# Vector-engine slot schedule: where the first-iteration gated product, weighted sum and state update are issued for each tile

A Trainium2 kernel in raw Bass, reviewed for correctness before it was run.

## The reference

~~~python
import numpy as np
import jax
import jax.numpy as jnp
def _softmax(x, axis=-1):
    return jax.nn.softmax(x, axis=axis)
def _gelu(x):
    return jax.nn.gelu(x, approximate=True)
def _silu(x):
    return jax.nn.silu(x)
def _sigmoid(x):
    return jax.nn.sigmoid(x)
def _layernorm(x, axis=-1, eps=1e-05):
    m = jnp.mean(x, axis=axis, keepdims=True)
    v = jnp.var(x, axis=axis, keepdims=True)
    return (x - m) / jnp.sqrt(v + eps)
def _scatter_add(tgt, idx, src, axis=0):
    return tgt.at[idx].add(src)
def _segment_sum(src, seg, n):
    return jax.ops.segment_sum(src, seg, n)
kernel_name = 'mk_audio_tower_d1_tok_audfeat1024_r4_b6c59b'
def setup_inputs(seed: int=0):
    np.random.seed(seed)
    _w = jnp.asarray
    def _rec_inputs():
        import jax
        import jax.numpy as jnp
        _rk = jax.random.key(seed)
        x = 0.00021031 + 1.00007 * jax.random.normal(jax.random.fold_in(_rk, 1), (8, 750, 256), jnp.float32)
        return x
    x = _rec_inputs()
    def _L0_tok_setup():
        import jax, jax.numpy as jnp
        import numpy as np
        DIM = 256
        SEGMENT_SIZE = 256
        DILATION_RATE = 2
        key = jax.random.key(seed)
        x = jax.random.normal(key, (4, 2048, DIM), dtype=jnp.float32)
        return {'x': x}
    _L0_tok_all = _L0_tok_setup()
    _L0_tok_in = {k: v for k, v in _L0_tok_all.items() if k in ()}
    del _L0_tok_all
    def _L0_attn_setup():
        import jax, jax.numpy as jnp
        import numpy as np
        DIM = 256
        def _circ_conv(x, key):
            D = x.shape[-1]
            return jnp.fft.irfft(jnp.fft.rfft(x, axis=-1) * jnp.fft.rfft(key), n=D, axis=-1)
        def _circ_corr(x, key):
            D = x.shape[-1]
            return jnp.fft.irfft(jnp.fft.rfft(x, axis=-1) * jnp.conj(jnp.fft.rfft(key)), n=D, axis=-1)
        key = jax.random.key(seed)
        k0, k1, k2 = jax.random.split(key, 3)
        B, T, D = (4, 512, DIM)
        x = jax.random.normal(k0, (B, T, D), dtype=jnp.float32)
        bind_key = jax.random.normal(k1, (D,), dtype=jnp.float32) * 0.02
        unbind_key = jax.random.normal(k2, (D,), dtype=jnp.float32) * 0.02
        gate = jnp.ones((1,), dtype=jnp.float32)
        decay = jnp.asarray(0.9, dtype=jnp.float32)
        return {'x': x, 'bind_key': bind_key, 'unbind_key': unbind_key, 'gate': gate, 'decay': decay}
    _L0_attn_all = _L0_attn_setup()
    _L0_attn_in = {k: v for k, v in _L0_attn_all.items() if k in ('bind_key', 'unbind_key', 'gate', 'decay')}
    del _L0_attn_all
    def _L0_ffn_setup():
        import jax, jax.numpy as jnp
        import numpy as np
        B, N, D = (4, 1024, 256)
        E, K, H, ITERS = (8, 2, 64, 2)
        DT = 0.1
        C = 2 * D
        def _gelu(x):
            return jax.nn.gelu(x, approximate=False)
        def _inl(ctrl, xs, vs, mu):
            a, b, g = jnp.split(ctrl, 3, axis=-1)
            v_next = jax.nn.sigmoid(a) * vs - jax.nn.softplus(b) * (xs - mu)
            x_next = xs + DT * jax.nn.sigmoid(g) * v_next
            return (x_next, v_next)
        def _experts(ctx, idx, w1, b1, w2, b2):
            out = jnp.zeros((ctx.shape[0], w2.shape[2]), ctx.dtype)
            for e in range(E):
                h = _gelu(ctx @ w1[e] + b1[e])
                o = h @ w2[e] + b2[e]
                out = out + jnp.where((idx == e)[:, None], o, jnp.float32(0))
            return out
        def _forward(x, integration_weight, mu, router_w1, router_b1, router_w2, router_b2, halt_w1, halt_b1, halt_w2, halt_b2, expert_w1, expert_b1, expert_w2, expert_b2, shared_w1, shared_b1, shared_w2, shared_b2, shared_weight, refine_w1, refine_b1, refine_w2, refine_b2):
            b, n, d = x.shape
            xf = x.reshape(b * n, d)
            logits = _gelu(xf @ router_w1 + router_b1) @ router_w2 + router_b2
            probs = jax.nn.softmax(logits, axis=-1)
            topk_p, topk_i = jax.lax.top_k(probs, K)
            topk_p = topk_p / jnp.sum(topk_p, axis=-1, keepdims=True)
            flat_idx = topk_i.reshape(-1)
            flat_w = topk_p.reshape(-1, 1)
            v = jnp.zeros_like(xf)
            integrated = xf
            for _ in range(ITERS):
                ctx = jnp.concatenate([integrated, v], axis=-1)
                shared_ctrl = _gelu(ctx @ shared_w1 + shared_b1) @ shared_w2 + shared_b2
                x_sh, v_sh = _inl(shared_ctrl, integrated, v, mu)
                sw = jax.nn.sigmoid(shared_weight)
                ctx_e = jnp.repeat(ctx, K, axis=0)
                x_e = jnp.repeat(integrated, K, axis=0)
                v_e = jnp.repeat(v, K, axis=0)
                ctrl = _experts(ctx_e, flat_idx, expert_w1, expert_b1, expert_w2, expert_b2)
                x_r, v_r = _inl(ctrl, x_e, v_e, mu)
                x_r = (x_r * flat_w).reshape(-1, K, d).sum(axis=1)
                v_r = (v_r * flat_w).reshape(-1, K, d).sum(axis=1)
                x_next = sw * x_sh + (1.0 - sw) * x_r
                v_next = sw * v_sh + (1.0 - sw) * v_r
                halt = jax.nn.sigmoid(_gelu(integrated @ halt_w1 + halt_b1) @ halt_w2 + halt_b2)
                integrated = integrated + halt * (x_next - integrated)
                v = v + halt * (v_next - v)
            refined = _gelu(integrated @ refine_w1 + refine_b1) @ refine_w2 + refine_b2
            out = xf + integration_weight * refined
            return out.reshape(b, n, d)
        key = jax.random.key(seed)
        ks = jax.random.split(key, 12)
        rn = lambda k, s, sc=0.02: jax.random.normal(k, s, dtype=jnp.float32) * sc
        z = lambda s: jnp.zeros(s, jnp.float32)
        return {'x': jax.random.normal(ks[0], (B, N, D), dtype=jnp.float32), 'integration_weight': jnp.full((D,), 0.5, jnp.float32), 'mu': z((D,)), 'router_w1': rn(ks[1], (D, D // 4)), 'router_b1': z((D // 4,)), 'router_w2': rn(ks[2], (D // 4, E)), 'router_b2': z((E,)), 'halt_w1': rn(ks[3], (D, D // 4)), 'halt_b1': z((D // 4,)), 'halt_w2': rn(ks[4], (D // 4, 1)), 'halt_b2': z((1,)), 'expert_w1': rn(ks[5], (E, C, H)), 'expert_b1': z((E, H)), 'expert_w2': rn(ks[6], (E, H, 3 * D)), 'expert_b2': z((E, 3 * D)), 'shared_w1': rn(ks[7], (C, H)), 'shared_b1': z((H,)), 'shared_w2': rn(ks[8], (H, 3 * D)), 'shared_b2': z((3 * D,)), 'shared_weight': jnp.float32(0.5), 'refine_w1': rn(ks[9], (D, 2 * D)), 'refine_b1': z((2 * D,)), 'refine_w2': rn(ks[10], (2 * D, D)), 'refine_b2': z((D,))}
    _L0_ffn_all = _L0_ffn_setup()
    _L0_ffn_in = {k: v for k, v in _L0_ffn_all.items() if k in ('integration_weight', 'mu', 'router_w1', 'router_b1', 'router_w2', 'router_b2', 'halt_w1', 'halt_b1', 'halt_w2', 'halt_b2', 'expert_w1', 'expert_b1', 'expert_w2', 'expert_b2', 'shared_w1', 'shared_b1', 'shared_w2', 'shared_b2', 'shared_weight', 'refine_w1', 'refine_b1', 'refine_w2', 'refine_b2')}
    del _L0_ffn_all
    return {'x': x, 'L0_attn_bind_key': _L0_attn_in['bind_key'], 'L0_attn_unbind_key': _L0_attn_in['unbind_key'], 'L0_attn_gate': _L0_attn_in['gate'], 'L0_attn_decay': _L0_attn_in['decay'], 'L0_ffn_integration_weight': _L0_ffn_in['integration_weight'], 'L0_ffn_mu': _L0_ffn_in['mu'], 'L0_ffn_router_w1': _L0_ffn_in['router_w1'], 'L0_ffn_router_b1': _L0_ffn_in['router_b1'], 'L0_ffn_router_w2': _L0_ffn_in['router_w2'], 'L0_ffn_router_b2': _L0_ffn_in['router_b2'], 'L0_ffn_halt_w1': _L0_ffn_in['halt_w1'], 'L0_ffn_halt_b1': _L0_ffn_in['halt_b1'], 'L0_ffn_halt_w2': _L0_ffn_in['halt_w2'], 'L0_ffn_halt_b2': _L0_ffn_in['halt_b2'], 'L0_ffn_expert_w1': _L0_ffn_in['expert_w1'], 'L0_ffn_expert_b1': _L0_ffn_in['expert_b1'], 'L0_ffn_expert_w2': _L0_ffn_in['expert_w2'], 'L0_ffn_expert_b2': _L0_ffn_in['expert_b2'], 'L0_ffn_shared_w1': _L0_ffn_in['shared_w1'], 'L0_ffn_shared_b1': _L0_ffn_in['shared_b1'], 'L0_ffn_shared_w2': _L0_ffn_in['shared_w2'], 'L0_ffn_shared_b2': _L0_ffn_in['shared_b2'], 'L0_ffn_shared_weight': _L0_ffn_in['shared_weight'], 'L0_ffn_refine_w1': _L0_ffn_in['refine_w1'], 'L0_ffn_refine_b1': _L0_ffn_in['refine_b1'], 'L0_ffn_refine_w2': _L0_ffn_in['refine_w2'], 'L0_ffn_refine_b2': _L0_ffn_in['refine_b2']}
def reference(x, L0_attn_bind_key, L0_attn_unbind_key, L0_attn_gate, L0_attn_decay, L0_ffn_integration_weight, L0_ffn_mu, L0_ffn_router_w1, L0_ffn_router_b1, L0_ffn_router_w2, L0_ffn_router_b2, L0_ffn_halt_w1, L0_ffn_halt_b1, L0_ffn_halt_w2, L0_ffn_halt_b2, L0_ffn_expert_w1, L0_ffn_expert_b1, L0_ffn_expert_w2, L0_ffn_expert_b2, L0_ffn_shared_w1, L0_ffn_shared_b1, L0_ffn_shared_w2, L0_ffn_shared_b2, L0_ffn_shared_weight, L0_ffn_refine_w1, L0_ffn_refine_b1, L0_ffn_refine_w2, L0_ffn_refine_b2):
    import jax
    import jax.numpy as jnp
    def _L0_tok_ref(x):
        import jax, jax.numpy as jnp
        import numpy as np
        DIM = 256
        SEGMENT_SIZE = 256
        DILATION_RATE = 2
        B, S, D = x.shape
        pad = -S % SEGMENT_SIZE
        x = jnp.pad(x, ((0, 0), (0, pad), (0, 0)))
        x = x.reshape(B, -1, SEGMENT_SIZE, D)
        x = x[:, :, ::DILATION_RATE, :]
        q = k = v = x
        scale = 1.0 / jnp.sqrt(jnp.asarray(D, dtype=x.dtype))
        scores = jnp.einsum('bsqd,bskd->bsqk', q, k) * scale
        probs = jax.nn.softmax(scores, axis=-1)
        attn = jnp.einsum('bsqk,bskd->bsqd', probs, v)
        return attn.reshape(B, -1, D)
    def _L0_attn_ref(x, bind_key, unbind_key, gate, decay):
        import jax, jax.numpy as jnp
        import numpy as np
        DIM = 256
        def _circ_conv(x, key):
            D = x.shape[-1]
            return jnp.fft.irfft(jnp.fft.rfft(x, axis=-1) * jnp.fft.rfft(key), n=D, axis=-1)
        def _circ_corr(x, key):
            D = x.shape[-1]
            return jnp.fft.irfft(jnp.fft.rfft(x, axis=-1) * jnp.conj(jnp.fft.rfft(key)), n=D, axis=-1)
        B, T, D = x.shape
        bound = _circ_conv(x, bind_key)
        d = jax.nn.sigmoid(decay)
        pos = jnp.arange(T, dtype=x.dtype)
        diff = pos[:, None] - pos[None, :]
        causal = diff >= 0
        decay_matrix = jnp.where(causal, d ** jnp.maximum(diff, 0.0), 0.0)
        hologram = jnp.einsum('ts,bsd->btd', decay_matrix, bound)
        retrieved = _circ_corr(hologram, unbind_key)
        return x + gate * retrieved
    def _L0_ffn_ref(x, integration_weight, mu, router_w1, router_b1, router_w2, router_b2, halt_w1, halt_b1, halt_w2, halt_b2, expert_w1, expert_b1, expert_w2, expert_b2, shared_w1, shared_b1, shared_w2, shared_b2, shared_weight, refine_w1, refine_b1, refine_w2, refine_b2):
        import jax, jax.numpy as jnp
        import numpy as np
        B, N, D = (4, 1024, 256)
        E, K, H, ITERS = (8, 2, 64, 2)
        DT = 0.1
        C = 2 * D
        def _gelu(x):
            return jax.nn.gelu(x, approximate=False)
        def _inl(ctrl, xs, vs, mu):
            a, b, g = jnp.split(ctrl, 3, axis=-1)
            v_next = jax.nn.sigmoid(a) * vs - jax.nn.softplus(b) * (xs - mu)
            x_next = xs + DT * jax.nn.sigmoid(g) * v_next
            return (x_next, v_next)
        def _experts(ctx, idx, w1, b1, w2, b2):
            out = jnp.zeros((ctx.shape[0], w2.shape[2]), ctx.dtype)
            for e in range(E):
                h = _gelu(ctx @ w1[e] + b1[e])
                o = h @ w2[e] + b2[e]
                out = out + jnp.where((idx == e)[:, None], o, jnp.float32(0))
            return out
        def _forward(x, integration_weight, mu, router_w1, router_b1, router_w2, router_b2, halt_w1, halt_b1, halt_w2, halt_b2, expert_w1, expert_b1, expert_w2, expert_b2, shared_w1, shared_b1, shared_w2, shared_b2, shared_weight, refine_w1, refine_b1, refine_w2, refine_b2):
            b, n, d = x.shape
            xf = x.reshape(b * n, d)
            logits = _gelu(xf @ router_w1 + router_b1) @ router_w2 + router_b2
            probs = jax.nn.softmax(logits, axis=-1)
            topk_p, topk_i = jax.lax.top_k(probs, K)
            topk_p = topk_p / jnp.sum(topk_p, axis=-1, keepdims=True)
            flat_idx = topk_i.reshape(-1)
            flat_w = topk_p.reshape(-1, 1)
            v = jnp.zeros_like(xf)
            integrated = xf
            for _ in range(ITERS):
                ctx = jnp.concatenate([integrated, v], axis=-1)
                shared_ctrl = _gelu(ctx @ shared_w1 + shared_b1) @ shared_w2 + shared_b2
                x_sh, v_sh = _inl(shared_ctrl, integrated, v, mu)
                sw = jax.nn.sigmoid(shared_weight)
                ctx_e = jnp.repeat(ctx, K, axis=0)
                x_e = jnp.repeat(integrated, K, axis=0)
                v_e = jnp.repeat(v, K, axis=0)
                ctrl = _experts(ctx_e, flat_idx, expert_w1, expert_b1, expert_w2, expert_b2)
                x_r, v_r = _inl(ctrl, x_e, v_e, mu)
                x_r = (x_r * flat_w).reshape(-1, K, d).sum(axis=1)
                v_r = (v_r * flat_w).reshape(-1, K, d).sum(axis=1)
                x_next = sw * x_sh + (1.0 - sw) * x_r
                v_next = sw * v_sh + (1.0 - sw) * v_r
                halt = jax.nn.sigmoid(_gelu(integrated @ halt_w1 + halt_b1) @ halt_w2 + halt_b2)
                integrated = integrated + halt * (x_next - integrated)
                v = v + halt * (v_next - v)
            refined = _gelu(integrated @ refine_w1 + refine_b1) @ refine_w2 + refine_b2
            out = xf + integration_weight * refined
            return out.reshape(b, n, d)
        return _forward(x, integration_weight, mu, router_w1, router_b1, router_w2, router_b2, halt_w1, halt_b1, halt_w2, halt_b2, expert_w1, expert_b1, expert_w2, expert_b2, shared_w1, shared_b1, shared_w2, shared_b2, shared_weight, refine_w1, refine_b1, refine_w2, refine_b2)
    h = _L0_tok_ref(x)
    h = h + _L0_attn_ref(_layernorm(h, axis=-1), L0_attn_bind_key, L0_attn_unbind_key, L0_attn_gate, L0_attn_decay)
    h = h + _L0_ffn_ref(_layernorm(h, axis=-1), L0_ffn_integration_weight, L0_ffn_mu, L0_ffn_router_w1, L0_ffn_router_b1, L0_ffn_router_w2, L0_ffn_router_b2, L0_ffn_halt_w1, L0_ffn_halt_b1, L0_ffn_halt_w2, L0_ffn_halt_b2, L0_ffn_expert_w1, L0_ffn_expert_b1, L0_ffn_expert_w2, L0_ffn_expert_b2, L0_ffn_shared_w1, L0_ffn_shared_b1, L0_ffn_shared_w2, L0_ffn_shared_b2, L0_ffn_shared_weight, L0_ffn_refine_w1, L0_ffn_refine_b1, L0_ffn_refine_w2, L0_ffn_refine_b2)
    return h
_drawn_inputs = setup_inputs
def setup_inputs(seed=0):
    import zlib
    import numpy as np
    out = dict(_drawn_inputs(seed))
    spreads = {'L0_ffn_integration_weight': (0.5, 0.6),
     'L0_ffn_mu': (0.0, 0.8),
     'L0_ffn_router_b1': (0.0, 2.0),
     'L0_ffn_router_b2': (0.0, 2.0),
     'L0_ffn_halt_b1': (0.0, 2.0),
     'L0_ffn_expert_b1': (0.0, 2.0),
     'L0_ffn_expert_b2': (0.0, 2.0),
     'L0_ffn_shared_b1': (0.0, 2.0),
     'L0_ffn_shared_b2': (0.0, 2.0),
     'L0_ffn_refine_b1': (0.0, 0.8),
     'L0_ffn_refine_b2': (0.0, 0.465)}
    factors = {'L0_ffn_router_w1': 35.096,
     'L0_ffn_router_w2': 25.572,
     'L0_ffn_halt_w1': 8.0,
     'L0_ffn_halt_w2': 8.0,
     'L0_ffn_expert_w1': 29.189,
     'L0_ffn_expert_w2': 25.077,
     'L0_ffn_shared_w1': 8.0,
     'L0_ffn_shared_w2': 8.0,
     'L0_ffn_refine_w1': 4.414,
     'L0_ffn_refine_w2': 4.101}
    for name, (base, spread) in spreads.items():
        noise = np.random.default_rng([zlib.crc32(name.encode()), seed]).standard_normal(out[name].shape)
        drawn = base * np.exp(spread * noise) if base else spread * noise
        out[name] = jnp.asarray(drawn.astype(out[name].dtype))
    for name, factor in factors.items():
        out[name] = (out[name] * factor).astype(out[name].dtype)
    return out
~~~

## The kernel before

This version passed the check below.

Parts that the change does not touch are left out, as marked.

~~~python
import concourse.bass as bass
from concourse import mybir
from contextlib import ExitStack
P = 128
BATCH, SEQ, D = 8, 750, 256
SEG, DIL = 256, 2
NS = -(-SEQ // SEG)
NT = BATCH * NS
TAIL = (SEQ - (NS - 1) * SEG + DIL - 1) // DIL
E, HID, REF = 8, 64, 512
KD = D // P
EC = E * HID // P
PC = EC - 1
ORDER = [1, 2, 3, 4, 5, 6, 0, 7]
REP, NREP = 36, 4
MR = (NREP - 1) * REP + E
BR = 3
NX = 2 * NS
LATE = NT - 3
LN_EPS = 1e-5
_KEPT = [[("ident", P)],
         [("part", 3), ("decay", 1), ("gate", 1), ("sw", 1), ("b1r", 1),
# ... lines 23 to 26 left out
_STAGED = [[("bind", KD * D), ("unbind", KD * D)],
# ... lines 28 to 32 left out
_ALL = sum(_KEPT + _STAGED, [])
# ... lines 34 to 41 left out
OFF = _offsets()
NKEPT, NSTAGED = _columns(_KEPT), _columns(_STAGED)
TAN, RB = BR * BR * D, BR * D
NWORK = NS * (TAN + RB) + 3 * BR * D + 2 * D
# ... lines 46 to 64 left out
PARTS = [slice(0, 2), slice(2, EC)]
ENDS = [slice(0, HID), slice(HID, P)]
def audio_layer(nc, x, turned_x, params, out):
    fp32, f32r, bf16 = mybir.dt.float32, mybir.dt.float32r, mybir.dt.bfloat16
    u32 = mybir.dt.uint32
    ALU, ACT, AX = mybir.AluOpType, mybir.ActivationFunctionType, mybir.AxisListType
    ctx = ExitStack()
    with ctx:
        def sb(name, shape, dt=fp32):
            return ctx.enter_context(nc.sbuf_tensor(name, shape, dt))
        def ps(name, cols):
            return ctx.enter_context(nc.psum_tensor(name, [P, cols], fp32))
        def sem(name):
            return ctx.enter_context(nc.semaphore(name))
# ... lines 79 to 97 left out
        SK = HID + 2
# ... lines 99 to 273 left out
        def _(pool):
            TT = nc.gpsimd.tensor_tensor
# ... lines 276 to 688 left out
        def _(act):
            AF = nc.scalar.activation
# ... lines 691 to 929 left out
                if t.newest() or m.exists() and not n.exists():
                    passed(act, rl1_ps, m, back=1)
                    state(x2T, pc, D, m, x2T_ps, x2T_sb)
                if n.exists():
                    unit(n, 2, u2_sb, u2_ps, ctl[1], 3)
                if t.low == 0:
                    act.wait_ge(set_dve, 5)
                    AF(r2[0][:, :, :].rearrange("p c m -> p (c m)"), staged("r2"), ACT.Copy).then_inc(set_act, 1)
            run(slot)
        @block.vector
        def _(dve):
            V = nc.vector
            links = [0]
            def link(ins):
                links[0] += 1
                ins.then_inc(dve_link, 1)
                dve.wait_ge(dve_link, links[0])
            for s in (NS - 1, 2 * NS - 1):
                last = V.memset(xa[s][96:P, :], 0.0)
            last.then_inc(pad_zero, 1)
            V.memset(half, 0.5)
            V.memset(mask[:, :, :], 0.0)
            V.memset(decays[:, :], 1.0)
            V.memset(ones[:, :], 1.0)
            for s in range(NS):
                link(V.memset(w3[s][:, :], 0.0))
            for s in (sab1, sab2):
                V.tensor_copy(s[HID:SK, 1, :], ones[HID:SK, :])
            def rates():
                dve.wait_ge(par_in[1], 16)
                dve.wait_ge(set_act, 1)
                link(V.tensor_scalar(dcol, dcol, 1.0, None, ALU.add))
                link(V.reciprocal(dcol, dcol))
                link(V.tensor_scalar(decays[:, :], decays[:, :], dcol, None, ALU.mult))
            def branch_rates():
                link(V.tensor_scalar(swc, swc, 1.0, None, ALU.add))
                link(V.reciprocal(swc, swc))
                link(V.tensor_scalar(omsw, swc, -1.0, 1.0, ALU.mult, ALU.add))
                V.tensor_scalar(homsw, omsw, 0.5, None, ALU.mult)
                link(V.tensor_scalar(nomsw, omsw, -0.5, None, ALU.mult))
                for s in range(NS):
                    link(V.tensor_copy(w3[s][:, 0:1], swc))
                link(V.tensor_scalar(hb2h, pv("hb2"), 0.5, None, ALU.mult))
            part = [par[:, OFF["part"][0] + i:OFF["part"][0] + i + 1] for i in range(3)]
            def gated_mix():
                dve.wait_ge(set_pe, 2)
                V.tensor_scalar(mix[:, :, :].rearrange("p k m -> p (k m)"), pa[:, :], pv("gate"), None,
                                ALU.mult).then_inc(set_dve, 1)
            def shared_weight_low(ks):
                dve.wait_ge(set_act, 2)
                w2bm = staged("w2b").rearrange("p (k m) -> p k m", k=3)
                for k in ks:
                    last = V.scalar_tensor_tensor(w2b[:, k, :], w2b[:, k, :].bitcast(fp32), part[k], w2bm[:, k, :],
                                                  ALU.mult, ALU.add)
                return last
            def first_weight_low():
                dve.wait_ge(set_act, 5)
                V.tensor_tensor(w1s_x[1][:, :, :, :], w1s[:, 0:KD, :, :], w1s_x[0][:, :, :, :].bitcast(fp32), ALU.subtract)
                V.tensor_tensor(w1e_x[1][:, :, :, :], w1e[:, 0:KD, :, :], w1e_x[0][:, :, :, :].bitcast(fp32),
                                ALU.subtract).then_inc(set_dve, 1)
            def refine_weight():
                dve.wait_ge(stage_in[4], 16)
                r2m = staged("r2").rearrange("p (c m) -> p c m", c=REF // P)
                V.tensor_tensor(r2m, r2m, pv("iw").unsqueeze(1).to_broadcast([P, REF // P, D]),
                                ALU.mult).then_inc(set_dve, 1)
            def routed_weight_low(k):
                dve.wait_ge(set_act, 3)
                last = V.tensor_tensor(w2e[1][:, k, :], staged("w2e").rearrange("p (k m) -> p k m", k=PC)[:, k, :],
                                       w2e[0][:, k, :].bitcast(fp32), ALU.subtract)
                if k == PC - 1:
                    last.then_inc(set_dve, 1)
            def shared_lo(tile, s_sb, sh, sab, done):
                passed(dve, s_sb, tile)
                V.tensor_tensor(sab[HID:P, 0, :], sh[0:HID, :], sab[0:HID, 0, :].bitcast(fp32), ALU.subtract).then_inc(done, 1)
            def mask_hi(tile, j, part, joint, done, read, back):
                passed(dve, read, tile, back=back, per=BR, step=j + 2)
                for i, c in enumerate(PARTS if j == 0 else [slice(0, EC)]):
                    passed(dve, me_sb, tile, per=2, step=i + j + 1)
                    passed(dve, e_sb, joint, per=2, step=i + j + 1)
                    V.tensor_tensor(hm[0][:, j, c, :], ge[:, c, part, :], pairs(tile, j, c), ALU.mult).then_inc(done, 1)
            def end_lo(tile, j, part, gl_v, hi_v, done):
                passed(dve, gl_v, tile)
                passed(dve, hi_v, tile, per=3, step=2 + j)
                r = ENDS[j]
                V.tensor_tensor(hm[0][ENDS[1 - j], j, PC, :], gl[r, PC, part, :], mexp[tile.s][r, 2 * PC + j, :],
                                ALU.mult).then_inc(done, 1)
            def part_lo(tile, part, gh_sb, gl_v, read):
                passed(dve, gh_sb, tile)
                passed(dve, read, tile, back=1, per=3)
                V.tensor_tensor(gl[:, :, part, :], ge[:, :, part, :], gh[:, :, part, :].bitcast(fp32),
                                ALU.subtract).then_inc(gl_v, 1)
            def first_halves(f):
                part_lo(f, 1, gh1_sb, gl1_v, hl1_g)
                passed(dve, tw_sb, f)
                V.tensor_scalar(w3[f.s][:, 1:2], tw[:, :], homsw, homsw, ALU.mult, ALU.add)
                V.tensor_scalar(w3[f.s][:, 2:3], tw[:, :], nomsw, homsw, ALU.mult, ALU.add).then_inc(w3_v, 1)
                passed(dve, w3_v, f)
            def last_refine_lo(o):
                passed(dve, rl2_ps, o, back=1)
                for i in range(2):
                    passed(dve, rgh_sb, o, step=1 + i)
                    c = slice(2 * i, 2 * i + 2)
                    V.tensor_tensor(rgp[1][:, c, :], rg[:, c, :], rgp[0][:, c, :].bitcast(fp32),
                                    ALU.subtract).then_inc(rgl_g, 1)
            def output(o):
                passed(dve, rl2_ps, o)
                passed(dve, base_g, o)
                if o.b > 0:
                    dve.wait_ge(y_out[o.s], 16 * o.b)
                V.tensor_tensor(y[o.s][:, :], refined(o), base[o.x][:, :], ALU.add).then_inc(y_v, 1)
            def gated(t):
                passed(dve, sp1_sb, t)
                V.scalar_tensor_tensor(pq[:, :, 1, :], tan[t.s][:, 1, :, :], 1.0, pq[:, :, 0, :], ALU.add,
                                       ALU.mult).then_inc(pq1_v, 1)
            def weighted(t):
                passed(dve, pq1_v, t)
                link(V.tensor_scalar(acc[:, :, :], pq[:, 0, :, :], w3[t.s][:, 0:1], None, ALU.mult))
                for j in range(1, BR):
                    link(V.scalar_tensor_tensor(acc[:, :, :], pq[:, j, :, :], w3[t.s][:, j:j + 1], acc[:, :, :],
                                                ALU.mult, ALU.add))
            def moved(t):
                passed(dve, th1_sb, t)
                link(V.tensor_scalar(nh[:, :], th1[:, t.s:t.s + 1], -0.5, -0.5, ALU.mult, ALU.add))
                passed(dve, u0_g, t)
                link(V.scalar_tensor_tensor(vu[t.s][:, :, :], acc[:, :, :], nh[:, :],
                                            u0[t.s][:, :].unsqueeze(1).to_broadcast([P, 2, D]), ALU.mult, ALU.mult))
                V.scalar_tensor_tensor(x1[t.s][:, :], vu[t.s][:, 1, :], 0.05, xf[t.s][:, :], ALU.mult,
                                       ALU.add).then_inc(x1_v, 1)
            def gates(m):
                if m.low == 0:
                    dve.wait_ge(set_pool, 3)
                passed(dve, u2_sb, m, per=BR)
                if m.low < NT - 2:
                    passed(dve, gate_sb, m)
                    return
                for j in range(BR):
                    last = V.tensor_scalar(gw[:, j, :], tan[m.s][:, 1, j, :], 1.0, w3[m.s][:, j:j + 1], ALU.add, ALU.mult)
                link(last)
            def velocity_gates(m):
                V.scalar_tensor_tensor(tan[m.s][:, 0, :, :], tan[m.s][:, 2, :, :], 1.0, gw[:, :, :], ALU.add, ALU.mult)
            def products(m):
                passed(dve, sp2_sb, m)
                V.tensor_tensor(tan[m.s][:, 1, :, :], rb[m.s][:, :, :], gw[:, :, :], ALU.mult).then_inc(prod_v, 1)
                passed(dve, prod_v, m)
            def summed(m):
                link(V.tensor_tensor(both[:, :, :], tan[m.s][:, 0:2, 0, :], tan[m.s][:, 0:2, 1, :], ALU.add))
                V.tensor_tensor(both[:, :, :], both[:, :, :], tan[m.s][:, 0:2, 2, :], ALU.add).then_inc(sums_v, 1)
            def second_moved(m):
                passed(dve, u1_g, m)
                passed(dve, sums_v, m)
                link(V.tensor_tensor(both[:, :, :], both[:, :, :], vu[m.s][:, :, :], ALU.mult))
                passed(dve, th2_sb, m)
                V.tensor_scalar(h2c[:, :], th2[:, m.s:m.s + 1], 0.025, 0.025, ALU.mult, ALU.add)
                link(V.scalar_tensor_tensor(t1[:, :], both[:, 0, :], 0.5, both[:, 1, :], ALU.mult, ALU.subtract))
                passed(dve, x2T_ps, m, back=1)
                V.scalar_tensor_tensor(x2[:, :], t1[:, :], h2c[:, :], x1[m.s][:, :], ALU.mult,
                                       ALU.add).then_inc(x2_v, 1)
            def slot(t):
                z, e, f, n, m, o = t.at(3), t.at(2), t.at(1), t.at(-1), t.at(-2), t.at(-3)
                last_in = n.exists() and not t.exists()
                if f.exists():
                    passed(dve, xnT_ps, f)
                    for q in range(KD):
                        carry = 0.0 if f.s == 0 else holo[f.s - 1][:, q, P - 1:P]
                        if f.s and q == 0:
                            passed(dve, scan_v, f, back=1)
                        last = V.tensor_tensor_scan(holo[f.s][:, q, :], decays[:, :], pc[:, q * P:(q + 1) * P], carry,
                                                    ALU.mult, ALU.add)
                    last.then_inc(scan_v, 1)
                    if f.low == 0:
                        gated_mix()
                if t.low == 0:
                    shared_weight_low(range(2, 3)).then_inc(set_dve, 1)
                if t.exists():
                    last_ps, back = (u2_ps, 2) if m.exists() else (u1_ps, 1)
                    mask_hi(t, 1, 1, t, hm1_v, last_ps, back)
                    for j in range(2):
                        end_lo(t, j, 1, gl1_v, hm1_v, en1_v)
                if f.exists():
                    passed(dve, retr_ps, f)
                    passed(dve, hx_g, f)
                    passed(dve, base_g, f, back=1)
                    link(V.tensor_tensor(h2[:, :], pd[:, 0:D], hx[:, :], ALU.add))
                    link(V.bn_stats(st[:, :], h2[:, :]))
                    passed(dve, rs2_g, f, back=1)
                    V.bn_aggr(mv2[:, :], st[:, :]).then_inc(mv2_v, 1)
                if n.exists() and t.exists() and n.low > 0:
                    weighted(n)
                if f.exists():
                    passed(dve, rs2_g, f)
                    passed(dve, mv2_v, f)
                    V.tensor_scalar(xf[f.s][:, :], h2[:, :], mv2[:, 0:1], rs2[:, :], ALU.subtract,
                                    ALU.mult).then_inc(xf_v, 1)
                    if f.low == 0:
                        branch_rates()
                        shared_weight_low(range(1))
                    if f.low == 1:
                        first_weight_low()
                if n.exists() and t.exists():
                    if n.low == 0:
                        gated(n)
                        weighted(n)
                    moved(n)
                if m.exists() and not last_in:
                    gates(m)
                    velocity_gates(m)
                if f.exists():
                    passed(dve, lg_ps, f)
                    link(V.tensor_tensor(lg[:, :], pd[:, 0:E], pv("b2r"), ALU.add))
                    link(V.max(top[:, :], lg[:, :]))
                    second = top[:, 1:2]
                    V.tensor_scalar(over[:, :], lg[:, :], second, None, ALU.is_gt)
                    V.tensor_scalar(tied[:, :], lg[:, :], second, None, ALU.is_equal)
                    link(V.tensor_scalar(need[:, :], top[:, 0:1], second, 1.0, ALU.is_equal, ALU.add))
                    link(V.tensor_tensor_scan(count[:, :], ones[:, 0:E], tied[:, :], 0.0, ALU.mult, ALU.add))
                    link(V.scalar_tensor_tensor(chosen[:, :], count[:, :], need[:, :], tied[:, :], ALU.is_le, ALU.mult))
                    link(V.tensor_tensor(chosen[:, :], chosen[:, :], over[:, :], ALU.add))
                    link(V.tensor_tensor_scan(place[:, :], ones[:, 0:E], chosen[:, :], 0.0, ALU.mult, ALU.add))
                    passed(dve, mT_ps, f, back=1)
                    copies = [P, NREP, E]
                    for j in range(2):
                        last = V.scalar_tensor_tensor(
                            mask[:, j, :].rearrange("p (r m) -> p r m", r=NREP)[:, :, 0:E],
                            place[:, :].unsqueeze(1).to_broadcast(copies), float(j + 1),
                            chosen[:, :].unsqueeze(1).to_broadcast(copies), ALU.is_equal, ALU.mult)
                    last.then_inc(mask_v, 1)
                    link(V.scalar_tensor_tensor(side[:, :], place[:, :], 1.5, chosen[:, :], ALU.subtract, ALU.mult))
                    passed(dve, tw_sb, f, back=1)
                    V.scalar_tensor_tensor(side[:, :], lg[:, :], -2.0, side[:, :], ALU.mult, ALU.mult,
                                           accum_out=dif[:, :]).then_inc(dif_v, 1)
                    if f.low == 0:
                        shared_weight_low(range(1, 2))
                if o.exists() and t.exists():
                    output(o)
                if m.exists() and not last_in and not t.newest():
                    products(m)
                    summed(m)
                if t.newest():
                    gated(t)
                    weighted(t)
                if n.exists() and t.exists():
                    shared_lo(n, s2_sb, sh2, sab2, sl2_v)
                    mask_hi(n, 0, 0, f, hm2_v, u1_ps, -1)
                if t.newest():
                    moved(t)
                if z.exists():
                    passed(dve, score_ps, z)
                    passed(dve, ex_sb, z, back=1)
                    V.tensor_scalar(sc[:, :], pd[:, 0:P], -float(D) ** -0.5, None, ALU.mult, ALU.min,
                                    accum_out=nmx[:, z.s:z.s + 1]).then_inc(smax_v, 1)
                    if z.low == 1:
                        rates()
                if e.exists():
                    passed(dve, ex_sb, e)
                    passed(dve, h_sb, e, back=1)
                    V.reciprocal(rinv[:, :], esum[:, e.s:e.s + 1]).then_inc(rinv_v, 1)
                if n.exists():
                    last_ps, back = (u1_ps, -1) if t.exists() else (u2_ps, 1)
                    joint = n.at(2)
                    if not t.exists():
                        mask_hi(n, 0, 0, joint, hm2_v, last_ps, back)
                    mask_hi(n, 1, 0, joint, hm2_v, last_ps, back)
                    part_lo(n, 0, gh2_sb, gl2_v, hl2_g)
                    for j in range(2):
                        end_lo(n, j, 0, gl2_v, hm2_v, en2_v)
                if t.exists() and not t.newest() and t.low > 0:
                    gated(t)
                if f.exists():
                    shared_lo(f, s1_sb, sh1, sab1, sl1_v)
                    if f.low == 0:
                        routed_weight_low(0)
                        routed_weight_low(1)
                    if f.low == 1:
                        refine_weight()
                    if f.low > 1:
                        first_halves(f)
                if e.exists():
                    passed(dve, h_sb, e)
                    link(V.bn_stats(st[:, :], h[:, :]))
                    passed(dve, rs1_g, e, back=1)
                    V.bn_aggr(mv1[:, :], st[:, :]).then_inc(mv1_v, 1)
                if f.low == 0:
                    routed_weight_low(2)
                if m.exists() and f.exists():
                    second_moved(m)
                if e.exists():
                    passed(dve, rs1_g, e)
                    passed(dve, mv1_v, e)
                    passed(dve, xnT_ps, e, back=1)
                    V.tensor_scalar(xn[:, :], h[:, :], mv1[:, 0:1], rs1[:, :], ALU.subtract,
                                    ALU.mult).then_inc(xn_v, 1)
                if f.exists():
                    last_ps, back = (u2_ps, 2) if n.exists() else (u1_ps, 1)
                    mask_hi(f, 0, 1, f, hm1_v, last_ps, back)
                    if f.low < 2:
                        first_halves(f)
                if m.exists():
                    if last_in:
                        gates(m)
                        velocity_gates(m)
                    if last_in or t.newest():
                        products(m)
                        summed(m)
                    if m.exists() and not f.exists():
                        second_moved(m)
                if t.newest():
                    shared_lo(t, s2_sb, sh2, sab2, sl2_v)
                if o.newest():
                    last_refine_lo(o)
                if o.exists() and not t.exists():
                    output(o)
            run(slot)
def _pack(i):
    import numpy as np
    a = {n: np.zeros((P, w), np.float32) for n, w in _ALL}
    a["ident"][:] = np.eye(P)
    for k, e in enumerate(ORDER):
        a["expand"][e, k * HID:(k + 1) * HID] = 1
    raised = np.zeros((P, 3), np.float32)
    raised[HID, 0] = 1
    raised[2 * REP:2 * REP + E, 1] = 1
    raised[0:E, 2] = 1
    a["part"][:] = raised - 1
    turn = (-(np.arange(D)[:, None] + np.arange(D)[None, :])) % D
    for name, key in (("bind", "L0_attn_bind_key"), ("unbind", "L0_attn_unbind_key")):
        a[name][:] = i[key][turn].reshape(KD, P, D).transpose(1, 0, 2).reshape(P, KD * D)
    a["decay"][:] = i["L0_attn_decay"]
    a["gate"][:] = i["L0_attn_gate"]
    f = {k[len("L0_ffn_"):]: v for k, v in i.items() if k.startswith("L0_ffn_")}
    a["sw"][:] = f["shared_weight"]
    chunks = lambda w: w.reshape(-1, P, w.shape[1]).transpose(1, 0, 2)
    a["w1r"][:] = chunks(f["router_w1"]).reshape(P, -1)
    a["b1r"][0:HID, 0] = f["router_b1"]
    a["w2r"][0:HID] = f["router_w2"]
    a["b2r"][:] = f["router_b2"]
    a["mu"][:] = f["mu"]
    a["iw"][:] = f["integration_weight"]
    a["rb2"][:] = f["refine_b2"]
    w1 = f["expert_w1"][ORDER].transpose(1, 0, 2).reshape(2 * D, E * HID)
    a["w1e"][:] = chunks(w1).reshape(P, -1)
    s = a["w1s"].reshape(P, 2 * KD, P)
    s[:, :, 0:HID] = chunks(f["shared_w1"])
    s[:, 0:KD, HID:P] = chunks(f["halt_w1"])
    order = np.r_[D:3 * D, 0:D]
    w2, b2 = f["expert_w2"][:, :, order], f["expert_b2"][:, order]
    a["w2e"][:] = chunks(w2[ORDER[0:2 * PC]].reshape(2 * PC * HID, 3 * D)).reshape(P, -1)
    twice = lambda w: np.tile(w, (P // HID, 1))
    a["w2a"][:] = np.concatenate([twice(w) for w in (f["shared_w2"][:, order], w2[ORDER[-2]], w2[ORDER[-1]])], axis=1)
    w2b = a["w2b"].reshape(P, 3, 3 * D)
    w2b[0:HID, 0] = f["shared_w2"][:, order]
    w2b[HID:HID + 2, 0] = f["shared_b2"][order]
    w2b[0:HID, 1] = w2[ORDER[-2]]
    w2b[HID:P, 2] = w2[ORDER[-1]]
    for r in range(2):
        w2b[(2 + r) * REP:(2 + r) * REP + E, 1] = b2
        w2b[r * REP:r * REP + E, 2] = b2
    a["w2h"][HID:P] = f["halt_w2"]
    a["r1"][:] = chunks(f["refine_w1"]).reshape(P, -1)
    a["r2"][:] = chunks(f["refine_w2"]).reshape(P, -1)
    a["b1e"][:] = f["expert_b1"][ORDER].reshape(EC, P).T
    a["b1s"][:, 0] = np.r_[f["shared_b1"], f["halt_b1"]]
    a["rb1"][:] = f["refine_b1"].reshape(REF // P, P).T
    a["hb2"][:] = f["halt_b2"]
    return np.concatenate([a[n] for n, _ in _ALL], axis=1)
def _turned(x):
    import numpy as np
    rows = np.zeros((BATCH, NS * P, D), np.float32)
    rows[:, 0:SEQ // DIL] = x[:, ::DIL]
    tiles = rows.reshape(NT, P, KD, P).transpose(0, 3, 2, 1)
    return np.ascontiguousarray(tiles).reshape(NT * P, KD * P)
def kernel(**inputs):
    import numpy as _np
    import concourse.bacc as _bacc
    from concourse import mybir as _mybir
    from concourse.bass_utils import run_bass_kernel_spmd as _run
    i = {k: _np.asarray(v) for k, v in inputs.items()}
    arrays = {"x_dram": _np.ascontiguousarray(i["x"].reshape(BATCH * SEQ, D)), "turned_dram": _turned(i["x"]),
              "params_dram": _pack(i)}
    nc = _bacc.Bacc("TRN2", target_bir_lowering=False, num_devices=1, dynamic_dma_scratch_size=2048)
    args = [nc.dram_tensor(n, a.shape, _mybir.dt.from_np(a.dtype), kind="ExternalInput").ap()
            for n, a in arrays.items()]
    out = nc.dram_tensor("out_dram", (NT * P, D), _mybir.dt.float32, kind="ExternalOutput").ap()
    audio_layer(nc, *args, out)
    r = _run(nc, [arrays], core_ids=[0])
    return r.results[0]["out_dram"].reshape(BATCH, NS * P, D)
~~~

## The change

The Vector engine runs a software pipeline over the 24 tiles. In one slot it handles several neighbouring tiles at different stages. The change trims the first-tile branch of the slot so that it issues only the weighted sum over the three branches and then the state update. The gated product is left to the place at the end of the slot where the steady-state tiles issue it.

~~~diff
--- before.py
+++ after.py
@@ -1126,9 +1126,8 @@
                     if f.low == 1:
                         first_weight_low()
                 if n.exists() and t.exists():
                     if n.low == 0:
-                        gated(n)
                         weighted(n)
                     moved(n)
                 if m.exists() and not last_in:
                     gates(m)
~~~

## The check

The check is the build for the chip, then a run in the instruction-level simulator with its race detector on. The run must end, and the outputs must be finite and agree with the reference within bounds. The ways it can end:

A. it passes
B. a data race: two accesses to the same memory (SBUF, PSUM or DRAM) that nothing orders, a PSUM bank conflict among them
C. a semaphore race: a wait that different increments can meet, or an increment or clear that is not ordered with a wait and can change what the wait sees
D. deadlock or hang: instructions wait on each other for ever, whether the build finds the cycle, the simulator stops, or the run times out
E. NaN or inf turns up in an output or on the way
F. wrong values: finite, but they differ from the reference by more than the check allows
G. a read of memory that was never written or still holds another tile's data, or an access out of bounds
H. the build refuses the kernel: no space, an operand or instruction that the hardware rules do not allow, or a check of the builder such as low-precision accumulation
I. the chip stops the program with an error

## The review, before the run

The edit removes one call, `gated(n)` under `if n.low == 0:`. The questions are who else issues that step for tile 0, and what waits on it.

**What `gated` does.** It waits with `passed(dve, sp1_sb, t)`. It then writes `pq[:, :, 1, :]` from `tan[t.s][:, 1, :, :]` and `pq[:, :, 0, :]`, and ends with `.then_inc(pq1_v, 1)`. In the code shown it is the only producer of `pq1_v`. The `_v` suffix marks a Vector-engine semaphore, and the change adds no increment elsewhere.

**Call sites left after the change.**
- `if t.exists() and not t.newest() and t.low > 0: gated(t)` runs late in the slot and covers tiles 1 to 22. Tile 0 is excluded by `t.low > 0`.
- `if t.newest(): gated(t)` covers tile 23 only.
- The deleted call ran in slot t=1 with n=0 and was the one issue for tile 0.

Before the change, each of the 24 tiles was gated exactly once. Afterwards there are 23 increments, and tile 0 has none.

**Who waits.** `weighted(t)` begins with `passed(dve, pq1_v, t)`. The body of `passed` is not shown. Its use with `per`, `step` and `back` fits a count of one per completed tile, so tile 0 waits for `pq1_v >= 1`, tile 1 for 2, and so on.

**Trace.**
- In slot t=0, the late `gated(t)` is skipped because `t.low` is 0. `pq1_v` stays 0.
- In slot t=1, n is tile 0. The early `weighted(n)` is skipped by `n.low > 0`.
- After the `f` work, the `n.low == 0` branch calls `weighted(n)`, which waits for `pq1_v >= 1`.
- The next increment would be `gated(t)` for t=1. It sits further down the same slot in the same in-order Vector stream, behind the wait, so the engine waits on an instruction it can never reach.

**Could the wait be met another way?** If tile 0 somehow got past, `weighted(1)` in slot 2 would need 2, and only tile 1 would have been gated, giving 1. The deficit of one never closes.

**Does something else fail earlier?**
- A read of unwritten `pq[:, :, 1, :]` or stale products would need `weighted(0)` to run. Its first `tensor_scalar` comes after the blocked wait, so G, E and F are not reached.
- A race through the lost `sp1_sb` wait is also not reached. That wait protected the reads in `gated` and, through `pq1_v`, those in `weighted`, and neither runs for tile 0.
- Vector instructions before this point are unchanged. Other engines run on until they need `x1_v` or later Vector results, then block on their existing waits.
- `link` counts are taken as instructions are emitted. `gated` does not use `link`, so `dve_link` stays consistent.

**Checked and safe.**
- Shapes, dtypes, SBUF and PSUM allocation are untouched, so the build has no new operand to refuse.
- `w3` is ready before use: `first_halves` finishes with a wait on `w3_v`.
- `moved` keeps its waits on `th1_sb` and `u0_g`.
- The `pq1_v` wait cannot simply be dropped. The Trainium skill's VectorE page reports stale reads when a Vector instruction reads what the one directly before it wrote with no semaphore between them, so `weighted` needs this wait (or an explicit drain) where it directly follows `gated`, as for the newest tile.
- The newest tile still pairs `gated(t)` with `weighted(t)`.

**Least trusted place.** The `n.low == 0` branch in `slot`, where `weighted(n)` now waits on a count that nothing has raised. The Vector engine stops in slot 1, `x1_v` never rises for tile 0, and the pipeline drains to a standstill.

Chances: A 2%, B 1%, C 1%, D 93%, E 0.5%, F 1%, G 1%, H 0.3%, I 0.2%.

Forecast: D

## The result

The version deadlocked.

~~~text
DeadlockException: Deadlock detected!
simulate(): machine quiescent with 11 timeline(s) still parked — deadlock:
  core 0 I-10082: parked on SemWait { wait: SyncWait { sync_type: semaphore, id: 191, ant_name: Some("pq1_v"), wait_mode: sem_ge_imm, wait_value: Some(1), wait_reg: None }, receive_overhead_ns: 7 }
  core 0 I-10084: parked on DeviceAcquire { device: Engine { engine: DVE, component: WAIT_STAGE }, role: OTHER, parts: DeviceParts { mask: 65535, mode: 0 } }
  core 0 I-10086: parked on DeviceAcquire { device: Engine { engine: DVE, component: WAIT_STAGE }, role: OTHER, parts: DeviceParts { mask: 65535, mode: 0 } }
  core 0 I-10088: parked on DeviceAcquire { device: Engine { engine: DVE, component: WAIT_STAGE }, role: OTHER, parts: DeviceParts { mask: 65535, mode: 0 } }
  core 0 I-1593: parked on SemWait { wait: SyncWait { sync_type: semaphore, id: 185, ant_name: Some("x1_v"), wait_mode: sem_ge_imm, wait_value: Some(1), wait_reg: None }, receive_overhead_ns: 12 }
  core 0 I-281: parked on SemWait { wait: SyncWait { sync_type: semaphore, id: 162, ant_name: Some("x1h_sb"), wait_mode: sem_ge_imm, wait_value: Some(1), wait_reg: None }, receive_overhead_ns: 8 }
  core 0 I-7034: parked on SemWait { wait: SyncWait { sync_type: semaphore, id: 142, ant_name: Some("x1T_ps"), wait_mode: sem_ge_imm, wait_value: Some(1), wait_reg: None }, receive_overhead_ns: 8 }
  core 0 I-7036: parked on DeviceAcquire { device: Engine { engine: Activation, component: WAIT_STAGE }, role: OTHER, parts: DeviceParts { mask: 65535, mode: 0 } }
  core 0 I-7037: parked on DeviceAcquire { device: Engine { engine: Activation, component: WAIT_STAGE }, role: OTHER, parts: DeviceParts { mask: 65535, mode: 0 } }
  core 0 I-7039: parked on DeviceAcquire { device: Engine { engine: Activation, component: WAIT_STAGE }, role: OTHER, parts: DeviceParts { mask: 65535, mode: 0 } }
  core 0 I-85: parked on SemWait { wait: SyncWait { sync_type: semaphore, id: 128, ant_name: Some("score_ps"), wait_mode: sem_ge_imm, wait_value: Some(5), wait_reg: None }, receive_overhead_ns: 0 }
  Core 0: DVE waits for an instruction of its own.
  Core 0: DVE is stuck at I-10082 (TensorScalarPtr, kernel.py:1046): pq1_v (Sem191) is 0 and must be >= 1. DVE I-10147 (TensorScalarPtr, kernel.py:1042) would add 1, but comes 39 instructions after this wait, on the same engine; 22 more instructions would add to it.
[cut]
~~~

## The repair

A later version passed the same check. Against the failing version:

~~~diff
--- before.py
+++ after.py
@@ -1099,18 +1099,20 @@
                     if f.low == 0:
                         gated_mix()
                 if t.low == 0:
                     shared_weight_low(range(2, 3)).then_inc(set_dve, 1)
                 if t.exists():
                     last_ps, back = (u2_ps, 2) if m.exists() else (u1_ps, 1)
                     mask_hi(t, 1, 1, t, hm1_v, last_ps, back)
                     for j in range(2):
                         end_lo(t, j, 1, gl1_v, hm1_v, en1_v)
+                if n.low == 0 and t.exists():
+                    gated(n)
                 if f.exists():
                     passed(dve, retr_ps, f)
                     passed(dve, hx_g, f)
                     passed(dve, base_g, f, back=1)
                     link(V.tensor_tensor(h2[:, :], pd[:, 0:D], hx[:, :], ALU.add))
                     link(V.bn_stats(st[:, :], h2[:, :]))
                     passed(dve, rs2_g, f, back=1)
                     V.bn_aggr(mv2[:, :], st[:, :]).then_inc(mv2_v, 1)
                 if n.exists() and t.exists() and n.low > 0:
~~~

## Why

**The fault.** `gated` writes `pq[:, :, 1, :]` and ends in `.then_inc(pq1_v, 1)`. `weighted` opens with `passed(dve, pq1_v, t)`. With `NS` = 3, `NT` is 24, so the tiles are 0 to 23. After the change, two calls to `gated` remain in `slot`:

- `if t.exists() and not t.newest() and t.low > 0:` skips tile 0.
- `if t.newest():` serves the last tile.

The deleted line, under `if n.low == 0:`, was the only call for tile 0. The `weighted(n)` under the same condition stayed.

**Order in the Vector stream.**
1. In the slot where t is 0, the late `gated(t)` is skipped, so `pq1_v` stays 0.
2. In the next slot, n is tile 0. The early `weighted(n)` is skipped by `n.low > 0`. The `n.low == 0` branch then issues `weighted(n)`, which is the waiter.
3. Further down that same slot, `gated(t)` for tile 1 is the first instruction that raises `pq1_v`.

The waiter comes first and the first raiser comes after it on the same engine. The raiser cannot start until the waiter passes, and the waiter needs the raiser.

**Match with the message.** DVE stands at kernel.py:1046 with `pq1_v (Sem191) is 0 and must be >= 1`. The instruction that would add 1, at kernel.py:1042, "comes 39 instructions after this wait, on the same engine; 22 more instructions would add to it". That makes 1 + 22 = 23 increments. It equals tiles 1 to 23, one short of 24. The distance between the two line numbers fits the `scalar_tensor_tensor` in `gated` and the first `tensor_scalar` in `weighted`.

**The other parked waits.** `x1_v` at >= 1 is raised in `moved`, which follows `weighted(n)`, so that wait is a consequence. By their names, `x1h_sb` and `x1T_ps` look like links further along the same chain, but their code is left out. The reason for `score_ps` at >= 5 is not visible either.

**The repair.** It adds two lines after the `end_lo` loop: `if n.low == 0 and t.exists():` and `gated(n)`. Tile 0 gets its increment again, earlier in the same slot than the `weighted(n)` that waits for it. The count is back to 24.

This is a cure, because `weighted` multiplies `pq[:, j, :, :]`, which includes the half that, in the code shown, only `gated` writes. Removing the wait instead would have left tile 0 without its product (not run).

The new place is earlier than the old one. The move itself is not what removes the deadlock: the version before the change, which passed, had the call directly in front of `weighted(n)`. Either place satisfies the wait. No other line differs in the repair.

**Not settled.** The body of `passed` is left out, so the rule for later tiles is read from its use. The tool confirms only the value 1 for tile 0. Whether the earlier place saves time is not shown.

## On a chip

The chip would very likely hang too, since the only increments of `pq1_v` sit behind the wait in the Vector engine's own stream. This rests on the code and on the Trainium skill's "TensorE: Matmul & The Clock Gate" page, which gives the Vector queue as strict first-in first-out; no run on a chip is shown.

## The review in hindsight

The review was right. The deciding step was to list every remaining call of `gated` with its guard and compare it with the tiles that `weighted` serves: "Afterwards there are 23 increments, and tile 0 has none." It then placed the wait and the next increment in one in-order stream, "behind the wait, so the engine waits on an instruction it can never reach". The tool's 1 + 22 increments and its wait at `pq1_v` >= 1 confirm both steps.

The form of `passed` was inferred from its use and marked as such, and the printed wait value agrees for tile 0. The review also ruled out an unwritten read of `pq` by noting that the first read stands after the blocked wait, which is why the deadlock comes first. No real flaw shows.

## What to carry to other kernels

When a call that raises a semaphore is removed or moved in a software pipeline, list the remaining calls with their guards and check that for every tile, the first and last included, the semaphore is still raised as many times as the waits on it count on (here once per tile). Then go through the waits on that semaphore: where the waiting engine itself raises it, confirm that enough increments stand before the wait in that engine's stream; where another engine raises it, check that the other engine can reach the increment without needing what follows the wait. A guard such as `t.low > 0` on the steady-state call is a reason to look for a special case elsewhere that carries the first tile, as it did here.
